# A change to a kernel

A Trainium2 kernel in Tile for eight cores. Each change is traced through the code before it is run; then its result is given, and at the end why.

## The inputs

From the reference program:

~~~python
kernel_name = 'mk_hybrid_d1_jaxref_r8_ff60ff'
~~~

The reference program's inputs, by name, type and shape, before any split over the cores:

~~~text
L0_attn_a_x: bfloat16 [8, 256, 256]
L0_attn_a_q_a_w: bfloat16 [192, 256]
L0_attn_a_q_b_w: bfloat16 [2048, 192]
L0_attn_a_kv_a_w: bfloat16 [128, 256]
L0_attn_a_kv_b_w: bfloat16 [3072, 64]
L0_attn_a_o_w: bfloat16 [256, 2048]
L0_attn_b_wq: bfloat16 [256, 16, 128]
L0_attn_b_wk: bfloat16 [256, 16, 128]
L0_attn_b_wv: bfloat16 [256, 16, 128]
L0_attn_b_wo: bfloat16 [16, 128, 256]
L0_ffn_Wg: bfloat16 [8, 256, 256]
L0_ffn_Wu: bfloat16 [8, 256, 256]
L0_ffn_Wd: bfloat16 [8, 256, 256]
L0_ffn_Wr: bfloat16 [256, 8]
L0_ffn_temperature: bfloat16 [1]
~~~

## The kernel

This version passes the check below.

~~~python
from collections import deque
import numpy as np
import ml_dtypes
from concourse import mybir
import concourse.bass as bass
F = mybir.dt.float32
B = mybir.dt.bfloat16
A = mybir.ActivationFunctionType
O = mybir.AluOpType
E = mybir.EngineType
BF = ml_dtypes.bfloat16
CENTER = 1.0 / np.e
LOWER = 0.5 - np.log(4.0 / 3.0)
def input_shard_spec():
    return {"L0_attn_a_x": (("core_a", "core_b", "hbm"), None, None)}
def _consts():
    ident = np.eye(128, dtype=np.float32)
    perm = np.zeros((128, 384), np.float32)
    for j in range(64):
        perm[j, j] = perm[j, 64 + j] = 1.0
        perm[64 + j, 128 + j] = perm[64 + j, 192 + j] = 1.0
    for i in range(32):
        for base in (256, 320):
            perm[64 + 2 * i + 1, base + 2 * i] = -1.0
            perm[64 + 2 * i, base + 2 * i + 1] = 1.0
    t = np.arange(256, dtype=np.float32)[None, :]
    tha = (1.0 / 10000.0 ** (np.arange(0, 64, 2, dtype=np.float32) / 64)).astype(np.float32)
    anga = tha[(np.arange(128) % 64) // 2][:, None] * t
    thb = np.power(np.float32(10000.0), -np.arange(64, dtype=np.float32) / 64)
    angb = thb[np.arange(128) % 64][:, None] * t
    c0 = np.concatenate([ident, perm], 1).astype(BF)
    c1 = np.concatenate([np.cos(anga), np.sin(anga), np.cos(angb), np.sin(angb), -np.sin(angb)], 1).astype(BF)
    return c0, c1
def kernel(tc, ins, outs):
    nc = tc.nc
    V, S, G, T = nc.vector, nc.scalar, nc.gpsimd, nc.tensor
    out = outs[0]
    c0, c1 = _consts()
    c0d = nc.inline_tensor(c0, name="const_perm")
    c1d = nc.inline_tensor(c1, name="const_rope")
    with tc.sbuf_pool(name="wts", bufs=1) as wp, tc.sbuf_pool(name="acts", bufs=1) as ap_, \
            tc.sbuf_pool(name="work", bufs=4) as wk, tc.sbuf_pool(name="work6", bufs=6) as wk6, tc.sbuf_pool(name="work2", bufs=2) as w2p, tc.sbuf_pool(name="small", bufs=4) as sm, tc.psum_pool(name="ps", bufs=8) as pp:
        def ps(shape, dt=F):
            return pp.tile(shape, dt, tag="ps", name="ps")
        def bc(ap, n):
            return ap.unsqueeze(1).to_broadcast([128, n, ap.shape[-1]])
        x0 = ap_.tile([128, 2, 256], B, name="x0")
        nc.sync.dma_start(out=x0[:], in_=ins["L0_attn_a_x"][0].rearrange("(t p) e -> p t e", p=128))
        C0 = wp.tile([128, 512], B, name="C0")
        nc.scalar.dma_start(out=C0[:], in_=c0d[:, :])
        kva = wp.tile([128, 256], B, name="kva")
        nc.sync.dma_start(out=kva[:], in_=ins["L0_attn_a_kv_a_w"][:, :])
        qa = wp.tile([96, 2, 256], B, name="qa")
        nc.scalar.dma_start(out=qa[:], in_=ins["L0_attn_a_q_a_w"].rearrange("(t p) e -> p t e", p=96))
        kvb = ins["L0_attn_a_kv_b_w"].rearrange("(h j) c -> j h c", j=192)
        bd = wp.tile([128, 16, 128], B, name="bd")
        nc.scalar.dma_start(out=bd[0:64, :, 0:64], in_=kvb[0:64])
        qb = [wp.tile([128, 4, 192], B, name=f"qb{g}") for g in range(4)]
        qbv = ins["L0_attn_a_q_b_w"].rearrange("(h p) r -> p h r", p=128)
        C1 = wp.tile([128, 5, 256], B, name="C1")
        c1v = c1d[:, :].rearrange("p (a t) -> p a t", a=5)
        for g in range(4):
            nc.sync.dma_start(out=qb[g][:], in_=qbv[:, g * 4:(g + 1) * 4, :])
            if g == 0:
                nc.sync.dma_start(out=C1[:, 0:2, :], in_=c1v[:, 0:2, :])
        ow = [ap_.tile([128, 2048], B, name=f"ow{c}", tag=f"big{c}") for c in range(2)]
        for c in range(2):
            nc.sync.dma_start(out=ow[c][:], in_=ins["L0_attn_a_o_w"].rearrange("(c p) f -> c p f", p=128)[c])
        kvbv = wp.tile([128, 16, 64], B, name="kvbv")
        nc.sync.dma_start(out=kvbv[:], in_=kvb[64:192])
        wr = wp.tile([128, 2, 8], B, name="wr")
        nc.sync.dma_start(out=wr[:], in_=ins["L0_ffn_Wr"].rearrange("(c p) e -> p c e", p=128))
        tmp_t = wp.tile([128, 1], B, name="tmp_t")
        nc.sync.dma_start(out=tmp_t[:], in_=ins["L0_ffn_temperature"][None, :].to_broadcast([128, 1]))
        wg = wp.tile([128, 2, 8, 256], B, name="wg")
        wu = wp.tile([128, 2, 8, 256], B, name="wu")
        wd = wp.tile([128, 2, 8, 256], B, name="wd")
        for e0 in (0, 4):
            for wt, nm in ((wg, "L0_ffn_Wg"), (wu, "L0_ffn_Wu"), (wd, "L0_ffn_Wd")):
                for c in range(2):
                    nc.sync.dma_start(out=wt[:, c, e0:e0 + 4, :],
                                      in_=ins[nm][e0:e0 + 4].rearrange("e (c p) f -> c p e f", p=128)[c])
        nc.sync.dma_start(out=C1[:, 2:5, :], in_=c1v[:, 2:5, :])
        wq = wp.tile([128, 2, 2, 16, 64], B, name="wq")
        wk_ = wp.tile([128, 2, 2, 16, 64], B, name="wk")
        wv = wp.tile([128, 2, 2048], B, name="wv")
        wo = wp.tile([128, 16, 256], B, name="wo")
        for wt, nm in ((wq, "L0_attn_b_wq"), (wk_, "L0_attn_b_wk")):
            src = ins[nm].rearrange("(c p) h (eo d) -> c p eo h d", p=128, eo=2)
            for c in range(2):
                for eo in range(2):
                    nc.sync.dma_start(out=wt[:, c, eo], in_=src[c][:, eo])
        nc.sync.dma_start(out=wv[:], in_=ins["L0_attn_b_wv"].rearrange("(c p) h d -> p c (h d)", p=128))
        nc.sync.dma_start(out=wo[:], in_=ins["L0_attn_b_wo"].rearrange("h p m -> p h m"))
        ident = C0[:, 0:128]
        perm = C0[:, 128:512]
        cosa, sina, cosb = C1[:, 0, :], C1[:, 1, :], C1[:, 2, :]
        sinpm = C1[:, 3:5, :]
        msched = tc.manual_schedule(engines={E.PE, E.Activation, E.DVE, E.Pool})
        msched.__enter__()
        wrm = wp.tile([128, 512], B, name="wrm")
        V.memset(wrm[:], 0.0)
        mhalf = wp.tile([128, 1], F, name="mhalf")
        G.memset(mhalf[:], -0.5)
        G.memset(bd[0:64, :, 64:128], 0.0)
        G.memset(bd[64:128, :, 0:64], 0.0)
        m8c = [wp.tile([128, 8], F, name=f"m8c{i}") for i in range(2)]
        for m in m8c:
            V.memset(m[:], -2.0)
        cbias = wp.tile([128, 1], F, name="cbias")
        V.memset(cbias[:], 0.5 - CENTER)
        dmy = wp.tile([128, 1], F, name="dmy")
        V.memset(dmy[:], 0.0)
        cv = ap_.tile([128, 2, 65], B, name="cv")
        G.memset(cv[:, :, 64:65], 1.0)
        vs = [ap_.tile([128, 16, 129], B, name=f"vs{t}") for t in range(2)]
        for t in range(2):
            G.memset(vs[t][:, :, 128:129], 1.0)
        wr32 = wp.tile([128, 2, 8], F, name="wr32")
        id32 = wp.tile([128, 128], F, name="id32")
        hrtmp = wp.tile([128, 1], F, name="hrtmp")
        def preload(func):
            S.activation(sm.tile([128, 1], F, name="dmo", tag="dmo")[:], dmy[:], func)
        pw_ = ps([128, 512])
        def warm(n):
            for _ in range(n):
                T.matmul(pw_[:], lhsT=wrm[:, 0:128], rhs=wrm[:], start=True, stop=True)
        bg = deque()
        def tick(n=1):
            for _ in range(n):
                if bg:
                    bg.popleft()()
        def flush():
            while bg:
                bg.popleft()()
        def ln_ops(xt, xn):
            st = sm.tile([128, 6], F, name="st", tag="st")
            mv = sm.tile([128, 2], F, name="mv", tag="mv")
            rs = sm.tile([128, 1], F, name="rs", tag="rs")
            return [
                lambda: V.bn_stats(st[:], xt),
                lambda: V.bn_aggr(mv[:], st[:]),
                lambda: (V.tensor_scalar(rs[:], mv[:, 1:2], 1e-5, None, op0=O.add),
                         G.tensor_tensor(rs[:], rs[:], mhalf[:], op=O.pow)),
                lambda: V.tensor_scalar(xn[:], xt, mv[:, 0:1], rs[:], op0=O.subtract, op1=O.mult),
            ]
        def lnT(xn, xnT, x32=None):
            pt = ps([128, 2, 128], xn.dtype)
            for c in range(2):
                T.transpose(pt[:, c, :], xn[:, c * 128:(c + 1) * 128], ident if x32 is None else id32[:])
            S.copy(xnT, pt[:])
            if x32 is not None:
                V.tensor_copy(x32, pt[:])
        def route_ops(x32, t, w):
            def tl(nm, n=8):
                return sm.tile([128, n], F, name=nm, tag="r_" + nm)
            th, nd, m1, w0, mx, mr, fb, se = [tl(n) for n in ("th", "nd", "m1", "w0", "mx", "mr", "fb", "se")]
            tt = tl("tt", 16)
            ws, ne, S1 = [tl(n, 1) for n in ("ws", "ne", "S1")]
            def first():
                z = ps([128, 8])
                for c in range(2):
                    T.matmul(z[:], lhsT=x32[:, c, :], rhs=wr32[:, c, :], start=c == 0, stop=c == 1)
                S.activation(th[:], z[:], A.Tanh, scale=hrtmp[:])
            return [
                first,
                lambda: (S.activation(nd[:], th[:], A.Abs, scale=0.5, bias=cbias[:]),
                         V.tensor_scalar(m1[:], th[:], 2.0 * LOWER - 1.0, None, op0=O.is_ge)),
                lambda: (S.activation(tt[:, 0:8], nd[:], A.Tanh, scale=5.0),
                         S.activation(tt[:, 8:16], nd[:], A.Tanh, scale=0.5 / 0.3),
                         V.scalar_tensor_tensor(m1[:], th[:], 0.0, m1[:], op0=O.is_le, op1=O.mult)),
                lambda: V.tensor_scalar(tt[:], tt[:], 1.0, 0.5, op0=O.add, op1=O.mult),
                lambda: V.reciprocal(tt[:], tt[:]),
                lambda: (V.max(mx[:], tt[:, 8:16]),
                         V.scalar_tensor_tensor(w0[:], tt[:, 0:8], 1.0, m1[:], op0=O.subtract, op1=O.mult, accum_out=ws[:])),
                lambda: V.tensor_copy(m8c[t][:, 0:2], mx[:, 0:2]),
                lambda: (V.match_replace(out=mr[:], in_to_replace=m8c[t][:], in_values=tt[:, 8:16], imm_value=1.0),
                         V.tensor_scalar(ne[:], ws[:], 1e-8, None, op0=O.is_lt)),
                lambda: V.tensor_tensor(fb[:], tt[:, 8:16], mr[:], op=O.subtract),
                lambda: V.scalar_tensor_tensor(se[:], fb[:], ne[:], w0[:], op0=O.mult, op1=O.add, accum_out=S1[:]),
                lambda: V.tensor_scalar(S1[:], S1[:], 1e-8, None, op0=O.max),
                lambda: V.reciprocal(S1[:], S1[:]),
                lambda: V.tensor_scalar(w[:], se[:], S1[:], None, op0=O.mult),
            ]
        def ffn(xs, xo, first, mid):
            N, LAG = 16, 4
            xn = [w2p.tile([128, 256], F, name="xn32", tag="xn32") for _ in range(2)]
            xnT = [w2p.tile([128, 2, 128], B, name="xnT", tag="xnTf") for _ in range(2)]
            x32 = [w2p.tile([128, 2, 128], F, name="x32", tag="x32") for _ in range(2)]
            w = [sm.tile([128, 8], F, name="w", tag="r_w") for _ in range(2)]
            hs = {}
            accP, accV = [None, None], [None, None]
            first(xn[0])
            lnT(xn[0], xnT[0][:], x32[0][:])
            rt = [route_ops(x32[t], t, w[t]) for t in range(2)]
            bg.extend(rt[0])
            for n in range(N + LAG):
                if n == 1:
                    bg.extend(ln_ops(xs[1][:], xn[1]))
                if n == 5:
                    lnT(xn[1], xnT[1][:], x32[1][:])
                    bg.extend(rt[1])
                mid(n)
                if n < N:
                    t, e = divmod(n, 8)
                    pg = ps([128, 2, 2, 128])
                    for i, wt in enumerate((wg, wu)):
                        for f in range(2):
                            for c in range(2):
                                T.matmul(pg[:, i, f, :], lhsT=wt[:, c, e, f * 128:(f + 1) * 128], rhs=xnT[t][:, c, :], start=c == 0, stop=c == 1)
                    tick(1)
                    sg = wk6.tile([128, 2, 128], B, name="sg", tag="s1")
                    hT = wk6.tile([128, 2, 128], B, name="hT", tag="s2")
                    S.activation(sg[:], pg[:, 0], A.Silu)
                    tick(1)
                    V.tensor_tensor(hT[:], pg[:, 1], sg[:], op=O.mult)
                    hs[n] = hT
                    if n == N - 1:
                        preload(A.Exp)
                    tick(1)
                if n >= LAG:
                    t, e = divmod(n - LAG, 8)
                    hT = hs.pop(n - LAG)
                    po = ps([128, 256])
                    for f in range(2):
                        T.matmul(po[:], lhsT=hT[:, f, :], rhs=wd[:, f, e, :], start=f == 0, stop=f == 1)
                    wt = w[t][:, e:e + 1]
                    if e in (0, 2, 4):
                        es = w2p.tile([128, 256], F, name="es", tag="es")
                        na = w2p.tile([128, 256], F, name="accP", tag=f"accP{t}")
                        S.activation(es[:], po[:], A.Copy, scale=wt)
                        G.tensor_tensor(na[:], es[:], xs[t][:] if e == 0 else accP[t][:], op=O.add)
                        accP[t] = na
                    else:
                        na = xo[t] if e == 7 else w2p.tile([128, 256], F, name="accV", tag=f"accV{t}")
                        if e == 1:
                            V.tensor_scalar(na[:], po[:], wt, None, op0=O.mult)
                        else:
                            if e == 7:
                                nb = w2p.tile([128, 256], F, name="accV", tag=f"accV{t}")
                                V.tensor_tensor(nb[:], accV[t][:], accP[t][:], op=O.add)
                                accV[t] = nb
                            V.scalar_tensor_tensor(na[:], po[:], wt, accV[t][:], op0=O.mult, op1=O.add)
                        accV[t] = na
                tick(1)
            flush()
        warm(6)
        xnA = [w2p.tile([128, 256], B, name="xnb", tag="xnb") for t in range(2)]
        la, lb = [ln_ops(x0[:, t, :], xnA[t]) for t in range(2)]
        la[0](); lb[0](); la[1](); lb[1](); la[2](); lb[2]()
        V.tensor_copy(bd[64:128, :, 64:128], ident[64:128, 64:128].unsqueeze(1).to_broadcast([64, 16, 64]))
        la[3](); lb[3]()
        qaT = wp.tile([128, 2, 256], B, name="qaT")
        kw = wp.tile([128, 2, 384], B, name="kw")
        for c in range(2):
            pk = ps([128, 384])
            T.matmul(pk[:], lhsT=kva[:, c * 128:(c + 1) * 128], rhs=perm, start=True, stop=True)
            S.copy(kw[:, c, :], pk[:])
        pt = ps([128, 2, 192], B)
        for c in range(2):
            for t in range(2):
                T.transpose(pt[:, c, t * 96:(t + 1) * 96], qa[:, t, c * 128:(c + 1) * 128], ident[0:96, 0:96])
        S.copy(qaT[:, :, 0:192], pt[:])
        S.copy(qaT[:, :, 192:256], pt[:, :, 128:192])
        warm(2)
        xnTa = ap_.tile([128, 2, 256], B, name="xnTa")
        for t in range(2):
            lnT(xnA[t], xnTa[:, :, t * 128:(t + 1) * 128])
        w2a = [wp.tile([128, 2, 4, 64], B, name=f"w2a{g}") for g in range(4)]
        w2b = [wp.tile([128, 4, 64], B, name=f"w2b{g}") for g in range(4)]
        def w2prep(g):
            pa = ps([128, 4, 2, 64])
            for j in range(4):
                T.matmul(pa[:, j], lhsT=qb[g][:, j, 0:128], rhs=bd[:, 4 * g + j, :], start=True, stop=True)
            pb = ps([128, 4, 64])
            for j in range(4):
                for k in range(2):
                    T.matmul(pb[64 * k:64 * k + 64, j], lhsT=qb[g][:, j, 128:192], rhs=bd[:, 4 * g + j, 64 * k:64 * k + 64], start=True, stop=True)
            S.copy(w2a[g][:].rearrange("p k h d -> p h k d"), pa[:])
            V.tensor_copy(w2b[g][:], pb[:])
        pq = ps([128, 2, 256])
        for m in range(2):
            for c in range(2):
                T.matmul(pq[:, m, :], lhsT=qaT[:, c, m * 128:(m + 1) * 128], rhs=xnTa[:, c, :], start=c == 0, stop=c == 1)
        xq = ap_.tile([128, 2, 256], B, name="xq")
        S.copy(xq[:], pq[:])
        w2prep(0)
        pkk = ps([128, 2, 256])
        pkc = ps([128, 512])
        for m in range(2):
            for c in range(2):
                T.matmul(pkk[:, m, :], lhsT=kw[:, c, (m + 1) * 128:(m + 2) * 128], rhs=xnTa[:, c, :], start=c == 0, stop=c == 1)
        for c in range(2):
            T.matmul(pkc[:, 0:256], lhsT=kw[:, c, 0:128], rhs=xnTa[:, c, :], start=c == 0, stop=c == 1)
        for t in range(2):
            for c in range(2):
                T.matmul(pkc[:, 256 + t * 64:256 + (t + 1) * 64], lhsT=xnTa[:, c, t * 128:(t + 1) * 128], rhs=kw[:, c, 0:64], start=c == 0, stop=c == 1)
        kc = ap_.tile([128, 256], B, name="kc")
        k1 = ap_.tile([128, 256], B, name="k1")
        k2 = ap_.tile([128, 256], B, name="k2")
        kt_ = ap_.tile([128, 4, 256], B, name="kt")
        V.tensor_tensor(kt_[:, 0:2, :], pkk[:], bc(cosa, 2), op=O.mult)
        V.tensor_tensor(kt_[:, 2:4, :], pkk[:], bc(sina, 2), op=O.mult)
        S.copy(kc[:], pkc[:, 0:256])
        S.copy(cv[:, :, 0:64], pkc[:, 256:384].rearrange("p (t c) -> p t c", t=2))
        V.tensor_tensor(k1[:], kt_[:, 0, :], kt_[:, 3, :], op=O.add)
        V.tensor_tensor(k2[:], kt_[:, 2, :], kt_[:, 1, :], op=O.subtract)
        owT = [ap_.tile([128, 8, 256], B, name=f"owT{i}", tag=f"big{2 + i}") for i in range(2)]
        wvo = wp.tile([128, 8, 256], B, name="wvo")
        def prep_owT(g):
            po = ps([128, 4, 256], B)
            for j in range(4):
                h = g * 4 + j
                for c in range(2):
                    T.transpose(po[:, j, c * 128:(c + 1) * 128], ow[c][:, h * 128:(h + 1) * 128], ident)
            S.copy(owT[g // 2][:, (g % 2) * 4:(g % 2) * 4 + 2, :], po[:, 0:2])
            V.tensor_copy(owT[g // 2][:, (g % 2) * 4 + 2:(g % 2) * 4 + 4, :], po[:, 2:4])
        def prep_wvo(g):
            pw = ps([128, 2, 256])
            for j in range(2):
                h = 4 * g + 2 * j
                T.matmul(pw[0:64, j, :], lhsT=kvbv[:, h, :], rhs=owT[h // 8][:, h % 8, :], start=True, stop=True)
                T.matmul(pw[64:128, j, :], lhsT=kvbv[:, h + 1, :], rhs=owT[h // 8][:, h % 8 + 1, :], start=True, stop=True)
            (S.copy if g % 2 else V.tensor_copy)(wvo[:, 2 * g:2 * g + 2, :], pw[:])
        pta = [ap_.tile([128, 2, 256], B, name=f"pta{h}", tag=f"pt{h}") for h in range(16)]
        on = [ap_.tile([128, 16, 64], B, name=f"ona{t}", tag=f"on{t}") for t in range(2)]
        oTa = [ap_.tile([128, 8, 128], B, name=f"oTa{t}", tag=f"oT{t}") for t in range(2)]
        recA = ap_.tile([128, 2, 16], F, name="recA")
        qs = {}
        def a_q(g):
            pc, pr = ps([128, 2, 256]), ps([128, 2, 256])
            for j in range(2):
                T.matmul(pc[:, j], lhsT=w2a[g][:, 0, 2 * j:2 * j + 2, :], rhs=xq[:, 0, :], start=j == 0, stop=False)
                T.matmul(pr[:, j], lhsT=w2a[g][:, 1, 2 * j:2 * j + 2, :], rhs=xq[:, 0, :], start=j == 0, stop=False)
            for j in range(2):
                T.matmul(pc[:, j], lhsT=w2b[g][0:64, 2 * j:2 * j + 2, :], rhs=xq[0:64, 1, :], start=False, stop=j == 1)
                T.matmul(pr[:, j], lhsT=w2b[g][64:128, 2 * j:2 * j + 2, :], rhs=xq[64:128, 1, :], start=False, stop=j == 1)
            qc = wk.tile([128, 2, 256], B, name="qc", tag="t1")
            q1 = wk.tile([128, 2, 256], B, name="q1", tag="t2")
            q2 = wk.tile([128, 2, 256], B, name="q2", tag="t3")
            S.copy(qc[:], pc[:])
            V.tensor_tensor(q1[:], pr[:], bc(cosa, 2), op=O.mult)
            V.tensor_tensor(q2[:], pr[:], bc(sina, 2), op=O.mult)
            qs[g] = (qc, q1, q2)
        def a_s(p):
            sc = [ps([128, 2, 256]), ps([128, 2, 256])]
            for k in range(2):
                for n, (kk, qq) in enumerate(zip((kc, k1, k2), qs[p // 2])):
                    for h in range(2):
                        r = slice(64 * h, 64 * h + 64)
                        T.matmul(sc[h][:, k, :], lhsT=kk[r, k * 128:(k + 1) * 128], rhs=qq[r, p % 2, :], start=n == 0, stop=n == 2)
            for h in range(2):
                S.activation(pta[2 * p + h][:], sc[h][:], A.Exp)
        def a_av(t, h0, nh):
            po = ps([128, nh, 65])
            for j in range(nh):
                for k in range(2):
                    T.matmul(po[:, j, :], lhsT=pta[h0 + j][:, k, t * 128:(t + 1) * 128], rhs=cv[:, k, :], start=k == 0, stop=k == 1)
            rc = recA[:, t, h0:h0 + nh]
            V.reciprocal(rc, po[:, :, 64])
            V.tensor_tensor(on[t][:, h0:h0 + nh, :], po[:, :, 0:64], rc.unsqueeze(2).to_broadcast([128, nh, 64]), op=O.mult)
        def a_T(t, p0, np_):
            pt = ps([128, np_, 128], B)
            for j in range(np_):
                p = p0 + j
                T.transpose(pt[:, j, :], on[t][:, 2 * p:2 * p + 2, :], ident)
            S.copy(oTa[t][:, p0:p0 + np_, :], pt[:])
        po_a = {}
        def a_o(t, p0, np_, xin, xo):
            if p0 == 0:
                po_a[t] = ps([128, 256])
            for p in range(p0, p0 + np_):
                T.matmul(po_a[t][:], lhsT=oTa[t][:, p, :], rhs=wvo[:, p, :], start=p == 0, stop=p == 7)
            if p0 + np_ == 8:
                V.tensor_tensor(xo[:], po_a[t][:], xin, op=O.add)
        def xt(nm, dt=F):
            return [ap_.tile([128, 256], dt, name=f"{nm}_{t}") for t in range(2)]
        x1, x2, x3, mine = xt("x1"), xt("x2"), xt("x3"), xt("mine", B)
        a_q(0)
        w2prep(1)
        for p in range(8):
            if p == 1:
                V.tensor_copy(id32[:], ident)
                V.tensor_copy(wr32[:], wr[:])
                V.reciprocal(hrtmp[:], tmp_t[:])
                V.tensor_scalar(hrtmp[:], hrtmp[:], 0.5, None, op0=O.mult)
            if p in (1, 3, 5):
                a_q(p // 2 + 1)
            a_s(p)
            if p in (0, 2):
                w2prep(2 + p // 2)
            if p >= 1:
                a_av(0, 2 * (p - 1), 2)
            if 1 <= p <= 4:
                prep_owT(p - 1)
            if 2 <= p <= 5:
                prep_wvo(p - 2)
            if p in (3, 5, 7):
                a_av(1, 4 * ((p - 3) // 2), 4)
            if p == 5:
                a_T(0, 0, 4)
            if p == 6:
                a_o(0, 0, 4, None, None)
        preload(A.Silu)
        a_av(0, 14, 2)
        a_T(1, 0, 4)
        a_T(0, 4, 4)
        a_o(1, 0, 4, None, None)
        a_o(0, 4, 4, x0[:, 0, :], x1[0])
        def first1(xn):
            ops = ln_ops(x1[0][:], xn)
            ops[0]()
            ops[1]()
            ops[2]()
            a_av(1, 12, 4)
            ops[3]()
            a_T(1, 4, 4)
            a_o(1, 4, 4, x0[:, 1, :], x1[1])
        xnB = [w2p.tile([128, 256], B, name="xnb", tag="xnb") for t in range(2)]
        xnTb = [ap_.tile([128, 2, 128], B, name=f"xnTb{t}") for t in range(2)]
        def mid1(n):
            if n == 13:
                bg.extend(ln_ops(x2[0][:], xnB[0]))
            if n == 18:
                flush()
                lnT(xnB[0], xnTb[0][:])
        ffn(x1, x2, first1, mid1)
        onb = [ap_.tile([128, 16, 128], B, name=f"onb{t}", tag=f"on{t}") for t in range(2)]
        oTb = [ap_.tile([128, 16, 128], B, name=f"oTb{t}", tag=f"oT{t}") for t in range(2)]
        recB = ap_.tile([128, 2, 16], F, name="recB")
        qk2 = [ap_.tile([128, 2, 2, 2, 256], B, name=f"qk{i}", tag=f"big{i}") for i in range(4)]
        qk = [qk2[p // 2][:, p % 2] for p in range(8)]
        ptb = [ap_.tile([128, 384], B, name=f"ptb{h}", tag=f"pt{h}") for h in range(16)]
        def b_qk(p, t, pool_add):
            ts = slice(t * 128, (t + 1) * 128)
            pe = ps([128, 2, 2, 128])
            for i, wt in enumerate((wq, wk_)):
                for eo in range(2):
                    for c in range(2):
                        T.matmul(pe[:, i, eo, :], lhsT=wt[:, c, eo, 2 * p:2 * p + 2, :], rhs=xnTb[t][:, c, :], start=c == 0, stop=c == 1)
            qe = wk.tile([128, 4, 128], B, name="qe", tag="t1")
            ca = wk.tile([128, 2, 2, 128], B, name="ca", tag="t2")
            sb_ = wk.tile([128, 2, 2, 128], B, name="sb_", tag="t3")
            S.copy(qe[:], pe[:].rearrange("p a b t -> p (a b) t"))
            def mul():
                V.tensor_tensor(ca[:].rearrange("p a b t -> p (a b) t"), qe[:], bc(cosb[:, ts], 4), op=O.mult)
                V.tensor_tensor(sb_[:], qe[:].rearrange("p (a b) t -> p a b t", a=2), sinpm[:, :, ts].unsqueeze(1).to_broadcast([128, 2, 2, 128]), op=O.mult)
            def add():
                en = G if pool_add else V
                for eo in range(2):
                    en.tensor_tensor(qk[p][:, :, eo, ts], ca[:, :, eo, :], sb_[:, :, 1 - eo, :], op=O.add)
            return mul, add
        def b_v(t, g, eng):
            pv = ps([128, 512])
            for c in range(2):
                T.matmul(pv[:], lhsT=xnTb[t][:, c, :], rhs=wv[:, c, g * 512:(g + 1) * 512], start=c == 0, stop=c == 1)
            (S.copy if eng == "s" else V.tensor_copy)(vs[t][:, 4 * g:4 * g + 4, 0:128], pv[:].rearrange("p (h d) -> p h d", h=4))
        def b_s(p):
            sc = [ps([128, 384]), ps([128, 384])]
            for kt, (oc, qs_) in enumerate(((slice(0, 256), slice(0, 256)), (slice(256, 384), slice(128, 256)))):
                for eo in range(2):
                    for h in range(2):
                        r = slice(64 * h, 64 * h + 64)
                        T.matmul(sc[h][:, oc], lhsT=qk[p][r, 1, eo, kt * 128:(kt + 1) * 128], rhs=qk[p][r, 0, eo, qs_], start=eo == 0, stop=eo == 1)
            for h in range(2):
                pt = ptb[2 * p + h]
                S.activation(pt[:], sc[h][:], A.Exp, scale=1.0 / 128.0)
                dg = pt[:].rearrange("p (a b) -> p a b", b=128)[:, 0:3:2, :]
                G.affine_select(dg, dg, pattern=[[0, 2], [1, 128]], compare_op=O.is_ge, fill=0.0, base=0, channel_multiplier=-1)
        def b_av(t, h0, nh):
            po = ps([128, nh, 129])
            for j in range(nh):
                pt = ptb[h0 + j]
                if t == 0:
                    T.matmul(po[:, j, :], lhsT=pt[:, 0:128], rhs=vs[0][:, h0 + j, :], start=True, stop=True)
                else:
                    T.matmul(po[:, j, :], lhsT=pt[:, 128:256], rhs=vs[0][:, h0 + j, :], start=True, stop=False)
                    T.matmul(po[:, j, :], lhsT=pt[:, 256:384], rhs=vs[1][:, h0 + j, :], start=False, stop=True)
            rc = recB[:, t, h0:h0 + nh]
            V.reciprocal(rc, po[:, :, 128])
            V.tensor_tensor(onb[t][:, h0:h0 + nh, :], po[:, :, 0:128], rc.unsqueeze(2).to_broadcast([128, nh, 128]), op=O.mult)
        def b_T(t, h0, nh):
            pT = ps([128, nh, 128], B)
            for j in range(nh):
                T.transpose(pT[:, j, :], onb[t][:, h0 + j, :], ident)
            S.copy(oTb[t][:, h0:h0 + nh, :], pT[:])
        po_b = {}
        def b_o(t, h0, nh):
            if h0 == 0:
                po_b[t] = ps([128, 256])
            for h in range(h0, h0 + nh):
                T.matmul(po_b[t][:], lhsT=oTb[t][:, h, :], rhs=wo[:, h, :], start=h == 0, stop=h == 15)
            if h0 + nh == 16:
                V.tensor_tensor(x3[t][:], po_b[t][:], x2[t][:], op=O.add)
        bg.extend(ln_ops(x2[1][:], xnB[1]))
        adds = deque()
        def rope(p, t):
            mul, add = b_qk(p, t, p % 2 == 1)
            tick(1)
            mul()
            adds.append(add)
            if len(adds) > 1:
                adds.popleft()()
        for p in range(8):
            rope(p, 0)
            if p % 2 == 1:
                b_v(0, p // 2, "s")
            if p == 6:
                flush()
                lnT(xnB[1], xnTb[1][:])
        av0 = [(0, 3), (3, 3), (6, 3), (9, 3), (12, 3), (15, 1)]
        for p in range(8 + 4):
            if p < 8:
                rope(p, 1)
            if p == 8:
                adds.popleft()()
            if p < 8 and p % 2 == 1:
                b_v(1, p // 2, "v")
            if p in (3, 5, 7, 9):
                b_s(p - 3)
                b_s(p - 2)
            if p in (6, 8, 10):
                for _ in range(2 if p < 10 else 1):
                    b_av(0, *av0.pop(0))
            if p == 10:
                b_T(0, 0, 8)
        preload(A.Silu)
        b_av(1, 0, 3)
        b_av(0, *av0.pop(0))
        b_av(1, 3, 3)
        b_o(0, 0, 8)
        b_T(0, 8, 8)
        b_av(1, 6, 3)
        b_o(0, 8, 8)
        def first2(xn):
            ops = ln_ops(x3[0][:], xn)
            ops[0]()
            ops[1]()
            ops[2]()
            b_av(1, 9, 3)
            b_T(1, 0, 8)
            ops[3]()
            b_av(1, 12, 3)
            b_av(1, 15, 1)
            b_o(1, 0, 8)
            b_T(1, 8, 8)
            b_o(1, 8, 8)
        ffn(x3, mine, first2, lambda n: None)
        msched.__exit__(None, None, None)
        every = [ap_.tile([128, 8, 256], B, name=f"every{t}", tag=f"big{t}") for t in range(2)]
        with tc.collective(replica_groups=[list(range(8))], shared_outs=[every[0][:], every[1][:]], sems=2) as cc:
            for t in range(2):
                cc.remote_dma_broadcast_einops(every[t][:], mine[t][:], remote_sem=cc.sems[t], repeat="R p f -> S p R f")
            for t in range(2):
                cc.wait_inc(cc.sems[t], 16, acquire=[every[t][:]])
        for t in range(2):
            nc.sync.dma_start(out=out.rearrange("r (t p) e -> t p r e", p=128)[t], in_=every[t][:])
~~~

## The check

Each version is built for the chip and then run in the instruction-level simulator with its race detector on. The run must end, and the outputs must be finite and agree with the reference within bounds. A version can fail by a data race, a semaphore race, a deadlock, NaN or inf, wrong values, a read of memory that it has not written, or a refusal by the build. The simulator fills memory that was never written with NaN and refuses most reads of bytes that still belong to an earlier tile. Tile gives a tile its slot at its first write; tiles of one tag take their slots in the order in which the code first writes them, while other ready work may be reordered; a deadlock over slots is found when the kernel is built.

## Change 1, to the kernel above

~~~diff
--- before.py
+++ after.py
@@ -96,8 +96,11 @@
         perm = C0[:, 128:512]
         cosa, sina, cosb = C1[:, 0, :], C1[:, 1, :], C1[:, 2, :]
         sinpm = C1[:, 3:5, :]
-        msched = tc.manual_schedule(engines={E.PE, E.Activation, E.DVE, E.Pool})
-        msched.__enter__()
+        def manual():
+            m = tc.manual_schedule(engines={E.PE, E.Activation, E.DVE, E.Pool})
+            m.__enter__()
+            return m
+        msched = [manual()]
         wrm = wp.tile([128, 512], B, name="wrm")
         V.memset(wrm[:], 0.0)
         mhalf = wp.tile([128, 1], F, name="mhalf")
@@ -182,7 +185,46 @@
                 lambda: V.reciprocal(S1[:], S1[:]),
                 lambda: V.tensor_scalar(w[:], se[:], S1[:], None, op0=O.mult),
             ]
-        def ffn(xs, xo, first, mid):
+        def gu(xnT, e, between=lambda: None):
+            pg = ps([128, 2, 2, 128])
+            for i, wt in enumerate((wg, wu)):
+                for f in range(2):
+                    for c in range(2):
+                        T.matmul(pg[:, i, f, :], lhsT=wt[:, c, e, f * 128:(f + 1) * 128], rhs=xnT[:, c, :], start=c == 0, stop=c == 1)
+            between()
+            sg = wk6.tile([128, 2, 128], B, name="sg", tag="s1")
+            S.activation(sg[:], pg[:, 0], A.Silu)
+            between()
+            return pg, sg
+        def gu_mult(hT, pg, sg):
+            V.tensor_tensor(hT[:], pg[:, 1], sg[:], op=O.mult)
+        def new_hT():
+            return wk6.tile([128, 2, 128], B, name="hT", tag="s2")
+        def down(hT, e):
+            po = ps([128, 256])
+            for f in range(2):
+                T.matmul(po[:], lhsT=hT[:, f, :], rhs=wd[:, f, e, :], start=f == 0, stop=f == 1)
+            return po
+        def ffn_plain(xs, xo):
+            for t in range(2):
+                xn = w2p.tile([128, 256], F, name="xn32", tag="xn32")
+                xnT = w2p.tile([128, 2, 128], B, name="xnT", tag="xnTf")
+                x32 = w2p.tile([128, 2, 128], F, name="x32", tag="x32")
+                w = sm.tile([128, 8], F, name="w", tag="r_w")
+                for op in ln_ops(xs[t][:], xn):
+                    op()
+                lnT(xn, xnT[:], x32[:])
+                for op in route_ops(x32, t, w):
+                    op()
+                acc = xs[t]
+                for e in range(8):
+                    hT = new_hT()
+                    gu_mult(hT, *gu(xnT, e))
+                    po = down(hT, e)
+                    na = xo[t] if e == 7 else w2p.tile([128, 256], F, name="accV", tag=f"accV{t}")
+                    V.scalar_tensor_tensor(na[:], po[:], w[:, e:e + 1], acc[:], op0=O.mult, op1=O.add)
+                    acc = na
+        def ffn(xs, xo, first, mid, guard=None):
             N, LAG = 16, 4
             xn = [w2p.tile([128, 256], F, name="xn32", tag="xn32") for _ in range(2)]
             xnT = [w2p.tile([128, 2, 128], B, name="xnT", tag="xnTf") for _ in range(2)]
@@ -195,35 +237,36 @@
             rt = [route_ops(x32[t], t, w[t]) for t in range(2)]
             bg.extend(rt[0])
             for n in range(N + LAG):
-                if n == 1:
+                if n == 1 and guard is None:
                     bg.extend(ln_ops(xs[1][:], xn[1]))
                 if n == 5:
                     lnT(xn[1], xnT[1][:], x32[1][:])
                     bg.extend(rt[1])
                 mid(n)
+                if guard is not None and n == LAG:
+                    flush()
+                    def redo():
+                        for op in ln_ops(xs[0][:], xn[0]):
+                            op()
+                        lnT(xn[0], xnT[0][:], x32[0][:])
+                        for op in route_ops(x32[0], 0, w[0]):
+                            op()
+                        for e in range(LAG):
+                            gu_mult(hs[e], *gu(xnT[0], e))
+                    guard(redo)
+                    bg.extend(ln_ops(xs[1][:], xn[1]))
                 if n < N:
                     t, e = divmod(n, 8)
-                    pg = ps([128, 2, 2, 128])
-                    for i, wt in enumerate((wg, wu)):
-                        for f in range(2):
-                            for c in range(2):
-                                T.matmul(pg[:, i, f, :], lhsT=wt[:, c, e, f * 128:(f + 1) * 128], rhs=xnT[t][:, c, :], start=c == 0, stop=c == 1)
-                    tick(1)
-                    sg = wk6.tile([128, 2, 128], B, name="sg", tag="s1")
-                    hT = wk6.tile([128, 2, 128], B, name="hT", tag="s2")
-                    S.activation(sg[:], pg[:, 0], A.Silu)
-                    tick(1)
-                    V.tensor_tensor(hT[:], pg[:, 1], sg[:], op=O.mult)
+                    pg, sg = gu(xnT[t], e, lambda: tick(1))
+                    hT = new_hT()
+                    gu_mult(hT, pg, sg)
                     hs[n] = hT
                     if n == N - 1:
                         preload(A.Exp)
                     tick(1)
                 if n >= LAG:
                     t, e = divmod(n - LAG, 8)
-                    hT = hs.pop(n - LAG)
-                    po = ps([128, 256])
-                    for f in range(2):
-                        T.matmul(po[:], lhsT=hT[:, f, :], rhs=wd[:, f, e, :], start=f == 0, stop=f == 1)
+                    po = down(hs.pop(n - LAG), e)
                     wt = w[t][:, e:e + 1]
                     if e in (0, 2, 4):
                         es = w2p.tile([128, 256], F, name="es", tag="es")
@@ -322,9 +365,16 @@
                 T.matmul(pw[0:64, j, :], lhsT=kvbv[:, h, :], rhs=owT[h // 8][:, h % 8, :], start=True, stop=True)
                 T.matmul(pw[64:128, j, :], lhsT=kvbv[:, h + 1, :], rhs=owT[h // 8][:, h % 8 + 1, :], start=True, stop=True)
             (S.copy if g % 2 else V.tensor_copy)(wvo[:, 2 * g:2 * g + 2, :], pw[:])
-        pta = [ap_.tile([128, 2, 256], B, name=f"pta{h}", tag=f"pt{h}") for h in range(16)]
-        on = [ap_.tile([128, 16, 64], B, name=f"ona{t}", tag=f"on{t}") for t in range(2)]
-        oTa = [ap_.tile([128, 8, 128], B, name=f"oTa{t}", tag=f"oT{t}") for t in range(2)]
+        pta, on, oTa, ptb, onb, oTb = [], [], [], [], [], []
+        def alloc_a():
+            pta[:] = [ap_.tile([128, 2, 256], B, name=f"pta{h}", tag=f"pt{h}") for h in range(16)]
+            on[:] = [ap_.tile([128, 16, 64], B, name=f"ona{t}", tag=f"on{t}") for t in range(2)]
+            oTa[:] = [ap_.tile([128, 8, 128], B, name=f"oTa{t}", tag=f"oT{t}") for t in range(2)]
+        def alloc_b():
+            ptb[:] = [ap_.tile([128, 384], B, name=f"ptb{h}", tag=f"pt{h}") for h in range(16)]
+            onb[:] = [ap_.tile([128, 16, 128], B, name=f"onb{t}", tag=f"on{t}") for t in range(2)]
+            oTb[:] = [ap_.tile([128, 16, 128], B, name=f"oTb{t}", tag=f"oT{t}") for t in range(2)]
+        alloc_a()
         recA = ap_.tile([128, 2, 16], F, name="recA")
         qs = {}
         def a_q(g):
@@ -425,12 +475,10 @@
                 flush()
                 lnT(xnB[0], xnTb[0][:])
         ffn(x1, x2, first1, mid1)
-        onb = [ap_.tile([128, 16, 128], B, name=f"onb{t}", tag=f"on{t}") for t in range(2)]
-        oTb = [ap_.tile([128, 16, 128], B, name=f"oTb{t}", tag=f"oT{t}") for t in range(2)]
+        alloc_b()
         recB = ap_.tile([128, 2, 16], F, name="recB")
         qk2 = [ap_.tile([128, 2, 2, 2, 256], B, name=f"qk{i}", tag=f"big{i}") for i in range(4)]
         qk = [qk2[p // 2][:, p % 2] for p in range(8)]
-        ptb = [ap_.tile([128, 384], B, name=f"ptb{h}", tag=f"pt{h}") for h in range(16)]
         def b_qk(p, t, pool_add):
             ts = slice(t * 128, (t + 1) * 128)
             pe = ps([128, 2, 2, 128])
@@ -545,8 +593,94 @@
             b_o(1, 0, 8)
             b_T(1, 8, 8)
             b_o(1, 8, 8)
-        ffn(x3, mine, first2, lambda n: None)
-        msched.__exit__(None, None, None)
+        inr = [wp.tile([128, 32], F, name=f"inr{i}") for i in range(2)]
+        cnt = sm.tile([128, 1], F, name="cnt")
+        ones = sm.tile([128, 1], F, name="ones")
+        V.memset(ones[:], 1.0)
+        flag = sm.tile([1, 1], mybir.dt.int32, name="flag")
+        def in_range(i, rec):
+            r = rec[:].rearrange("p a b -> p (a b)")
+            V.tensor_scalar(inr[i][:], r, 1e-20, None, op0=O.is_ge)
+            V.scalar_tensor_tensor(inr[i][:], r, 1e20, inr[i][:], op0=O.is_le, op1=O.mult)
+        def find_flag():
+            in_range(0, recA)
+            in_range(1, recB)
+            V.tensor_tensor(inr[0][:], inr[0][:], inr[1][:], op=O.add)
+            V.tensor_reduce(cnt[:], inr[0][:], axis=mybir.AxisListType.X, op=O.add)
+            pf = ps([128, 1])
+            T.matmul(pf[0:1, :], lhsT=cnt[:], rhs=ones[:], start=True, stop=True)
+            V.tensor_scalar(flag[:], pf[0:1, :], 8191.5, None, op0=O.is_lt)
+        def softmax_T(sc, dst, t, scale, causal):
+            sf = w2p.tile([128, 256], F, name="sf", tag="xn32")
+            V.tensor_scalar(sf[:], sc, scale, None, op0=O.mult)
+            if causal:
+                G.affine_select(sf[:], sf[:], pattern=[[-1, 256]], compare_op=O.is_ge, fill=-1e30, base=t * 128, channel_multiplier=1)
+            nm = sm.tile([128, 1], F, name="nm", tag="st")
+            V.tensor_reduce(nm[:], sf[:], axis=mybir.AxisListType.X, op=O.max)
+            V.tensor_scalar(nm[:], nm[:], -1.0, None, op0=O.mult)
+            pe = w2p.tile([128, 256], B, name="pe", tag="xnb")
+            S.activation(pe[:], sf[:], A.Exp, bias=nm[:])
+            for k in range(2):
+                if dst(k) is not None:
+                    pt = ps([128, 128], B)
+                    T.transpose(pt[:], pe[:, k * 128:(k + 1) * 128], ident)
+                    V.tensor_copy(dst(k), pt[:])
+        def with_max():
+            alloc_a()
+            for p in range(8):
+                if p % 2 == 0:
+                    a_q(p // 2)
+                for h in range(2):
+                    r = slice(64 * h, 64 * h + 64)
+                    for t in range(2):
+                        ts = slice(t * 128, (t + 1) * 128)
+                        sc = ps([128, 256])
+                        for n, (kk, qq) in enumerate(zip((kc, k1, k2), qs[p // 2])):
+                            T.matmul(sc[:], lhsT=qq[r, p % 2, ts], rhs=kk[r, :], start=n == 0, stop=n == 2)
+                        softmax_T(sc[:], lambda k: pta[2 * p + h][:, k, ts], t, 1.0, False)
+            for t in range(2):
+                for h0 in range(0, 16, 4):
+                    a_av(t, h0, 4)
+                a_T(t, 0, 4)
+                a_T(t, 4, 4)
+                a_o(t, 0, 4, None, None)
+                a_o(t, 4, 4, x0[:, t, :], x1[t])
+            ffn_plain(x1, x2)
+            alloc_b()
+            for t in range(2):
+                for op in ln_ops(x2[t][:], xnB[t]):
+                    op()
+                lnT(xnB[t], xnTb[t][:])
+                for p in range(8):
+                    mul, add = b_qk(p, t, False)
+                    mul()
+                    add()
+                for g in range(4):
+                    b_v(t, g, "v")
+            for h in range(16):
+                p, r = h // 2, slice(64 * (h % 2), 64 * (h % 2) + 64)
+                for t in range(2):
+                    ts = slice(t * 128, (t + 1) * 128)
+                    sc = ps([128, 256])
+                    for eo in range(2):
+                        T.matmul(sc[:], lhsT=qk[p][r, 0, eo, ts], rhs=qk[p][r, 1, eo, :], start=eo == 0, stop=eo == 1)
+                    softmax_T(sc[:], lambda k: (ptb[h][:, 0:128] if k == 0 else None) if t == 0 else ptb[h][:, 128 + k * 128:256 + k * 128], t, 1.0 / 128.0, True)
+            for t in range(2):
+                for h0 in range(0, 15, 3):
+                    b_av(t, h0, 3)
+                b_av(t, 15, 1)
+                b_T(t, 0, 8)
+                b_T(t, 8, 8)
+                b_o(t, 0, 8)
+                b_o(t, 8, 8)
+        def guard(redo):
+            msched.pop().__exit__(None, None, None)
+            with tc.If(nc.values_load(flag[0:1, 0:1], engines=[E.PE, E.Activation, E.DVE, E.Pool, E.SP], min_val=0, max_val=1) != 0):
+                with_max()
+                redo()
+            msched.append(manual())
+        ffn(x3, mine, first2, lambda n: find_flag() if n == 2 else None, guard)
+        msched.pop().__exit__(None, None, None)
         every = [ap_.tile([128, 8, 256], B, name=f"every{t}", tag=f"big{t}") for t in range(2)]
         with tc.collective(replica_groups=[list(range(8))], shared_outs=[every[0][:], every[1][:]], sems=2) as cc:
             for t in range(2):
~~~

### Trace

1. Hunks in order.
   - (a) `manual()` wraps the manual-schedule entry, and `msched` becomes a one-element list.
   - (b) `gu`, `gu_mult`, `new_hT`, `down` and `ffn_plain` are split out. They use tags `ps`, `s1`, `s2`, `xn32`, `xnTf`, `x32`, `r_w` and `accV{t}`.
   - (c) `ffn` takes `guard`. With it, the second row half's layer norm moves from n == 1 to after the guard at n == 4, and `redo` rewrites `xn[0]`, `xnT[0]`, `x32[0]`, `w[0]` and `hs[0..3]`.
   - (d) `alloc_a` and `alloc_b` make fresh tiles on tags `pt{h}`, `on{t}` and `oT{t}`, bufs=1.
   - (e) `inr`, `cnt`, `ones`, `flag`, `find_flag`, `softmax_T`, `with_max` and `guard` are new. `softmax_T` takes `sf` on `xn32`, `nm` on `st` and `pe` on `xnb`. The manual schedule is left, an `If` is traced, and a new one is entered.

2. Hunk (b) in the normal path. `gu` issues the same eight matmuls, then `between()`, the Silu, and `between()`. `gu_mult` follows and `hs[n] = hT` is stored. `new_hT()` is now called after the Silu, but a slot is taken at first write, which is still the multiply. `down` is the old pair of matmuls. The first `ffn` passes `guard=None`, so n == 1 still queues the layer norm. It is unchanged.

3. Does the flag read finished data? `find_flag` runs at n == 2. `first2` finishes `b_av(1, 15, 1)` before n == 0, so all 32 columns of `recB` are written; `recA` was filled in the first attention. In range, each entry gives 1e20 from `op0=O.is_le, op1=O.mult` only if the scalar and tensor operands are read in that order: (r <= 1e20) * inr, which is 1 or 0. The sum per partition is 32 + 32 = 64, and 64 * 128 = 8192 against 8191.5. The flag is 0 on normal data. `cnt` is fp32 [128, 1], `ones` is fp32 [128, 1], and the output is one PSUM row, so the matmul shapes agree. `flag` is read from PSUM by VectorE and written to SBUF. This closes.

4. Hunk (d): do the bufs=1 tags free in time? The old `ptb` is last read in `first2` by `b_av`, and `onb` and `oTb` by `b_T` and `b_o` there. The new `pta`, `on` and `oTa` are first written in `with_max`, after that. The new `ptb` is first written after `a_av` has read every `pta`. The functions read through the lists, which `pta[:] = ...` refills in place. Nothing after the `If` reads them. Closed.

5. Tag `xn32`, two slots. At the guard `xn[0]` of the second `ffn` has been written and is written again by `redo`, so it holds one slot across `with_max`. `xn[1]` is first written only after the guard, since the n == 1 branch requires `guard is None`. One slot remains for each `sf` and then for the two `xn` tiles in `ffn_plain`, each finished before the next needs it. Slots come from a free pool, so one free slot is enough. `xnTf` and `x32` behave the same: index 0 is held, index 1 is not yet written. Closed by the moved layer norm.

6. Tag `s2`, six slots. At n == 4, `hs[0]` to `hs[3]` are live and rewritten by `redo`; two slots remain for `ffn_plain`. `r_w` has four slots: one held, two used in `ffn_plain`. `accV{t}` alternates two tiles: trip e writes a new one while reading the one before. `ps` has eight banks, and `with_max` needs about four at most at a time. These close.

7. Tag `xnb`, also in `w2p` with bufs=2. Who holds its slots? The tiles are `xnA[0]`, `xnA[1]`, then `xnB[0]`, `xnB[1]`, then every `pe`. `xnA` is last read by `lnT(xnA[t], ...)` early on, so it is gone. `xnB[0]` is first written by the layer norm queued at n == 13 of the first `ffn`, `xnB[1]` by `bg.extend(ln_ops(x2[1][:], xnB[1]))`. Both occupy the two slots from then on.

8. When are those slots released? A tile's release depends on all of its accessors. Before the change the last readers were the two `lnT(xnB[...])` calls. The change adds, inside `with_max`:
   `for op in ln_ops(x2[t][:], xnB[t]):` and `lnT(xnB[t], xnTb[t][:])`.
   These use the same two tile objects, since `alloc_b` refills only `ptb`, `onb` and `oTb`. So both slots stay taken at least until that point in `with_max`.

9. Does `pe` need a slot before then? First trip: p=0, h=0, t=0 calls `softmax_T(sc[:], ...)`, whose `S.activation(pe[:], sf[:], A.Exp, bias=nm[:])` is the first write of a `pe` on `xnb`. Both slots are held, with zero free. A release of `xnB[0]` needs the second-block layer norm, which reads `x2[0]`. That is written by `ffn_plain(x1, x2)`, which reads `x1`, written by `a_o`, which reads `oTa`, `on` and then `pta`. `pta` is written by `V.tensor_copy(dst(k), pt[:])` from the transpose of `pe`. So `pe` waits for a release that depends on `pe`.

10. Could reordering, or the flag being 0, break the cycle? The chain is data dependence, so no order of ready work helps. The slots are settled while the kernel is built, whichever branch the data would take. Could the rewrite of `xnB` count as a new tile? Tiles come from `tile()` calls, and none stands between. In contrast with `xn32`, where only one of two slots is held, here both are.

11. Remaining places, briefly. In `softmax_T` for the causal case, `base=t * 128`, channel step 1 and pattern -1 keep key <= query. For `ptb`, t=1 gives columns 128:256 and 256:384, which `b_av` reads. `affine_select` on GpSimd touches SBUF only. `softmax_T` evacuates PSUM through VectorE. `redo` precedes the `accP` and `accV` updates, which start at n == 4 after the guard. No earlier build refusal shows in these lines; how `values_load` and the re-entered manual schedule are checked is not printed.

12. Weighing. The `xnb` cycle holds on every schedule and is met when slots are allocated, before any simulation. The other tags have a free slot. Forecast: the build finds a deadlock over the slots of `xnb`, with `pe` waiting for `xnB`.

Verdict before the run: it deadlocks (chance of passing: 4 in 100).

### Result

The version deadlocked.

~~~text
concourse.bass_interp.DeadlockException: Deadlock detected!
Tile pe_2024 (needed by I-2025, InstActivation from kernel.py::622) is waiting for a slot of tag 'xnb' of pool 'work2' (bufs=2); all of that tag's slots are held by xnb_773, xnb_774.
If the tiles on a line above must be live at the same time, raise bufs= for their tag or give some of them another tag.
Core 0, ins I-2027, InstMatmult from kernel.py::626 deadlocked waiting for instruction I-2025, InstActivation from kernel.py::622 to complete in instruction I-2027
Core 0, ins I-2028, InstTensorCopy from kernel.py::627 deadlocked waiting for instruction I-2027, InstMatmult from kernel.py::626 to complete in instruction I-2028
Core 0, ins I-2030, InstMatmult from kernel.py::626 deadlocked waiting for instruction I-2025, InstActivation from kernel.py::622 to complete in instruction I-2030
Core 0, ins I-2030, InstMatmult from kernel.py::626 deadlocked waiting for instruction I-2027, InstMatmult from kernel.py::626 to start in instruction I-2030
Core 0, ins I-2031, InstTensorCopy from kernel.py::627 deadlocked waiting for instruction I-2030, InstMatmult from kernel.py::626 to complete in instruction I-2031
Core 0, ins I-2033, InstMatmult from kernel.py::639 deadlocked waiting for instruction I-2030, InstMatmult from kernel.py::626 to start in instruction I-2033
Core 0, ins I-2034, InstMatmult from kernel.py::639 deadlocked waiting for instruction I-2033, InstMatmult from kernel.py::639 to start in instruction I-2034
Core 0, ins I-2034, InstMatmult from kernel.py::639 deadlocked waiting for instruction I-2030, InstMatmult from kernel.py::626 to start in instruction I-2034
Core 0, ins I-2035, InstMatmult from kernel.py::639 deadlocked waiting for instruction I-2034, InstMa
~~~

## Trying a fix

Steps 8 and 9 found it: pe_2024, written by I-2025, waits while xnb_773 and xnb_774, the two xnB tiles, hold tag 'xnb' (bufs=2). The branch must stop extending their lives; fresh tiles for its layer norm do that without more space. The message is cut at the end.

~~~diff
--- before.py
+++ after.py
@@ -649,7 +649,8 @@
             alloc_b()
             for t in range(2):
-                for op in ln_ops(x2[t][:], xnB[t]):
+                xnb2 = w2p.tile([128, 256], B, name="xnb2", tag="xnb")
+                for op in ln_ops(x2[t][:], xnb2):
                     op()
-                lnT(xnB[t], xnTb[t][:])
+                lnT(xnb2, xnTb[t][:])
                 for p in range(8):
                     mul, add = b_qk(p, t, False)
~~~

The old xnB tiles now end at their transposes before the branch, so every pe finds a slot. Each xnb2 follows the last pe of the first attention and ends before the next pe. Tags xn32, xnTf, x32, s2 and r_w keep a free slot each, and no space is added. The remaining risk is a fault that the deadlock hid, in the conditional load or the re-entered manual schedule. Chance of passing: 77 in 100.

The patched version passed the check.

The run confirms that the slot cycle is gone and that no second fault in the check lay behind it; the patched version was not run on a chip. The patch cures the fault, adds no wait beyond slot reuse, and gives up no part of the change. The code shows no other place to mend. With the flag at 0, as step 3 expects on normal data, the passing outputs do not test the values that the branch computes.

## Why change 1 failed

The deciding rule is that a tile keeps its slot until all its accessors are done, and that an accessor inside an `If` counts whatever the flag will be. It comes from the Tile model and is borne out by both runs. Before the change, the two `lnT(xnB[...])` calls ended the pair and nothing took a slot of `xnb` after it, so two slots were enough.

On a chip. The build stops while the instructions are being ordered, so no program exists and nothing reaches a chip.

The trace in hindsight. Steps 7 to 9 decided it, and step 10 rightly rejects reordering and a zero flag as escapes.

Step 3 is wrong in "each entry gives 1e20": an entry in range gives 1, as the formula in the same sentence has it, and its sum of 64 rests on that; the outcome does not turn on it. Step 6's "`with_max` needs about four at most at a time" is an estimate that the trace did not count; the passing build shows that eight banks suffice, not that count. The claims of steps 5 and 6 that the free slots of `xn32`, `xnTf`, `x32` and `s2` suffice are borne out by the patched version, which leaves those users where they were and builds. Step 11's doubt over `values_load` and the re-entered manual schedule is settled for the check by the patched version, which leaves both alone.

To carry over. When a late block reuses an existing tile object instead of allocating a new one, recount the slots of its tag: its life now reaches to that block, and any new tile of the tag needed before then must still find a free slot.
